# A change to a kernel

A Trainium2 kernel in raw Bass. Each change is traced through the code before it is run; then its result is given, and at the end why.

## The inputs

From the reference program:

~~~python
kernel_name = 'mk_adj_resnorm_d1_adj_r2_5f6a17'
_drawn_inputs = setup_inputs
def setup_inputs(seed: int=0):
    np.random.seed(seed)
    _w = jnp.asarray
    def _rec_inputs():
        import jax
        import jax.numpy as jnp
        _gk = jax.random.key(seed)
        x = -9.806e-05 + 1 * jax.random.normal(jax.random.fold_in(_gk, 1), (2048, 128), jnp.float32)
        _a = jax.random.bernoulli(jax.random.fold_in(_gk, 2), 0.00195312, (2048, 2048))
        _a = jnp.logical_or(_a, jnp.swapaxes(_a, -1, -2))
        _a = jnp.logical_or(_a, jnp.eye(2048, dtype=bool))
        _af = _a.astype(jnp.float32)
        _af = _af * jax.random.uniform(jax.random.fold_in(_gk, 3), (2048, 2048), jnp.float32, 0.05, 1)
        adj = _af
        return (x, adj)
    x, adj = _rec_inputs()
    def _L0_gnn_setup():
        import jax, jax.numpy as jnp
        import numpy as np
        N_NODE = 2048
        N_FEA_IN = 128
        N_FEA_OUT = 128
        key = jax.random.key(seed)
        k_x, k_a, k_w, k_att = jax.random.split(key, 4)
        stdv_w = 1.0 / np.sqrt(N_FEA_OUT)
        stdv_a = 1.0 / np.sqrt(2 * N_FEA_OUT)
        X = jax.random.normal(k_x, (N_NODE, N_FEA_IN), dtype=jnp.float32)
        A = jax.random.uniform(k_a, (N_NODE, N_NODE), dtype=jnp.float32)
        W = jax.random.uniform(k_w, (N_FEA_IN, N_FEA_OUT), minval=-stdv_w, maxval=stdv_w, dtype=jnp.float32)
        a = jax.random.uniform(k_att, (1, 2 * N_FEA_OUT), minval=-stdv_a, maxval=stdv_a, dtype=jnp.float32)
        return {'X': X, 'A': A, 'W': W, 'a': a}
    _L0_gnn_all = _L0_gnn_setup()
    _L0_gnn_in = {k: v for k, v in _L0_gnn_all.items() if k in ('W', 'a')}
    del _L0_gnn_all
    return {'x': x, 'adj': adj, 'L0_gnn_W': _L0_gnn_in['W'], 'L0_gnn_a': _L0_gnn_in['a']}
def setup_inputs(seed=0):
    import zlib
    import numpy as np
    out = dict(_drawn_inputs(seed))
    spreads = {}
    factors = {}
    for name, (base, spread) in spreads.items():
        noise = np.random.default_rng([zlib.crc32(name.encode()), seed]).standard_normal(out[name].shape)
        drawn = base * np.exp(spread * noise) if base else spread * noise
        out[name] = jnp.asarray(drawn.astype(out[name].dtype))
    for name, factor in factors.items():
        out[name] = (out[name] * factor).astype(out[name].dtype)
    return out
~~~

## The kernel

This version passes the check below. Parts that the changes do not touch are left out, as marked.

~~~python
import concourse.bass as bass
from concourse import mybir
from contextlib import ExitStack
import numpy as np
P = 128
W = 512
FEAT = 128
SLOPE = 0.01
EPS = 1e-5
TINY = 1e-18
NODES = 2048
# ... lines 12 to 22 stand in the diff
    q = np.arange(P)
    b = (q % 32) // NB
    cols = [np.where(b == 0, 1.0, SLOPE), np.where(b == 0, q % NB, -(q % NB)), 1.0 - b, -1.0 * b]
    rows = np.concatenate([np.arange(NB) + NB - 1.0, np.arange(NS) * 1.0, np.arange(NB) * P, np.arange(NB) * P + P - 1.0])
    cst = np.concatenate([np.stack(cols, 1), np.broadcast_to(rows, (P, rows.size))], 1).astype(np.float32)
    before = (q[:, None] < q[None, :]).astype(np.float32)
    ids = np.stack(np.broadcast_arrays(np.arange(NB)[None, :], q[:, None]), 2).astype(np.float32)
    return cst, before, ids
def graph_attention_layernorm(nc, xT, x, adjT, w, wT, a2, cst, before, ids, out):
    F32 = mybir.dt.float32
    F16 = mybir.dt.float16
# ... lines 34 to 39 left out
    N = NODES
    NC = N // W
    H = N // 2
    NG = 3
    ctx = ExitStack()
    with ctx:
        def sb(name, shape, dt=F32):
            return ctx.enter_context(nc.sbuf_tensor(name, shape, dt))
        def sem(name):
# ... lines 49 to 56 stand in the diff
        D = sb("D", [P, 2, NS, P], F16)
        xws = sb("xws", [P, N])
        tmp = sb("tmp", [P, N])
        wgt = sb("wgt", [P, N], F16)
        sums = sb("sums", [P, N], F16)
        E = sb("E", [P, 2, NB, R], F16)
        rcol = sb("rcol", [P, NB])
        ccol = sb("ccol", [P, NB])
        rs = sb("rs", [P, NB])
        cs = sb("cs", [P, NB])
        rank = sb("rank", [P, 2, NB])
        ranku = sb("ranku", [P, NB], U32)
        rest = sb("rest", [P, NB])
        perm = sb("perm", [P, 2, 3, NB], U32)
        onesb = sb("onesb", [P, 1], BF16)
        rslot = sb("rslot", [P, NS])
        cstt = sb("cstt", [P, 4 + NB + NS + 2 * NB])
        ident = sb("ident", [P, P])
        a2s = sb("a2s", [P, 2])
        shift = sb("shift", [P, NB])
        ebias = sb("ebias", [P, NB])
        split = sb("split", [P, 2, NB], U32)
        incl = sb("incl", [P, NB * NB])
        place = sb("place", [P, 2, NB])
        grp = sb("grp", [P, NB])
        sc = sb("sc", [P, 8])
        t16 = sb("t16", [P, 4, NB])
        eexp = sb("eexp", [P, 2, NB])
        steps = sb("steps", [P, 2, NS])
        lohi = sb("lohi", [P, 2, NB], I32)
        jk = sb("jk", [P, NS], I32)
        mask = sb("mask", [P, NB])
        epst = sb("epst", [P, 2])
        stats = sb("stats", [P, NB, 6])
        mv = sb("mv", [P, NB, 2])
        rstd = sb("rstd", [P, NB])
        xTs = tmp
        wTs = stage[:, N:N + FEAT]
        ws = stage[:, N + FEAT:N + 2 * FEAT]
        wa = stage[:, N + 2 * FEAT:N + 4 * FEAT].rearrange("p (i q) -> p i q", i=2)
        vals = xws[:, 0:5 * NB].bitcast(BF16).rearrange("p (i b v) -> p i b v", i=2, v=5)
        sorted5 = xws[:, 128:128 + 10 * NB].rearrange("p (i v b) -> p i v b", i=2, v=5)
        tie = xws[:, 384:384 + 3 * P // 2].bitcast(BF16).rearrange("p (i q) -> p i q", i=3)
        tri = xws[:, 640:640 + P]
        idt = xws[:, 768:768 + 2 * NB].rearrange("p (b v) -> p b v", v=2)
        less = xws[:, 800:864].bitcast(BF16)
        ones16 = xws[:, 864:928].bitcast(BF16)
        cmp3 = xws[:, 1024:1024 + NB * NB].rearrange("p (j b) -> p j b", j=NB)
        spread = xws[:, 1536:1536 + NB * NB]
        onesr = xws[:, 1792:1792 + P]
        flags = [D[:, :, :, :].rearrange("p a s j -> p (a s j)")[:, i * N:(i + 1) * N].bitcast(BF16) for i in range(3)]
        lowhot = flags[0].rearrange("p (b j) -> p b j", b=NB)
        hot = flags[2][:, 0:NB * NB]
        hot3 = hot.rearrange("p (m j) -> p m j", m=NB)
# ... lines 111 to 123 stand in the diff
        B16 = D[:, :, 0:NB, :]
        HT = rrow
        xs = stage[:, 0:N]
        y = crow[:, :].rearrange("p (b f) -> p b f", b=NB)
        d_xw = dram("d_xw", [N, FEAT])
# ... lines 129 to 151 stand in the diff
            return (tmp[:, o:o + (s1 - s0) * P], [D[:, d, s0:s1, :].rearrange("p s j -> p (s j)") for d in range(2)], s1)
        @block.sync
        def _(sp):
            sp.dma_start(wTs[:, :], wT).then_inc(S["in_w"], 16)
# ... lines 156 to 160 left out
            sp.dma_start(cstt[:, :], cst).then_inc(S["in_c"], 16)
            sp.wait_ge(S["xw_sb"], 1)
            sp.dma_start(d_xw.rearrange("(b p) f -> p b f", p=P), stage[:, 0:N].rearrange("p (b f) -> p b f", b=NB)
                         ).then_inc(S["xw_out"], 16)
            sp.wait_ge(S["bt_added"], NB * NC)
            sp.dma_start(xs.rearrange("p (b f) -> p b f", b=NB), x.rearrange("(b p) f -> p b f", p=P)).then_inc(S["x_in"], 16)
            sp.wait_ge(S["b_out"], 16 * NB)
            for g in range(2):
                sp.dma_start(Bs[:, g * N // 2:(g + 1) * N // 2].rearrange("p (b f) -> p b f", b=NB // 2),
# ... lines 170 to 176 left out
        def _(pool):
            nc.gpsimd.memset(ident[:, :], 1.0).then_inc(S["const"], 1)
            nc.gpsimd.memset(epst[:, 0:1], EPS).then_inc(S["const"], 1)
            nc.gpsimd.memset(epst[:, 1:2], TINY).then_inc(S["const"], 1)
            nc.gpsimd.memset(E[:, :, :, :], 0.0).then_inc(S["e_zero"], 1)
            pool.wait_ge(S["const"], 3)
            nc.gpsimd.affine_select(out=ident[:, :], in_=ident[:, :], compare_op=ALU.is_equal, fill=0.0, base=0,
                                    pattern=[[-1, P]], channel_multiplier=1).then_inc(S["const"], 1)
            nc.gpsimd.iota(ramp16[:, :], pattern=[[1, N]], base=0, channel_multiplier=0,
                           allow_small_or_imprecise_dtypes=True).then_inc(S["ramp"], 1)
            nc.gpsimd.memset(onesb[:, :], 1.0).then_inc(S["const"], 1)
# ... lines 188 to 228 stand in the diff
        def transpose_back(pe, c):
            pe.wait_ge(S["ht_sb"], c + 1)
            for b in range(4 * c, 4 * c + 4):
                mm = nc.tensor.transpose(num[c][:, (b % 4) * P:(b % 4 + 1) * P], HT[:, b * P:(b + 1) * P], ident[:, :])
            mm.then_inc(S["h_t"], 1)
        @block.tensor
        def _(pe):
            pe.wait_ge(S["in_w"], 32)
            nc.tensor.matmul(bt[0][:, 0:2], wTs[:, :], a2s[:, :], start=True, stop=True).then_inc(S["p_wa"], 1)
# ... lines 238 to 240 left out
            for i in (1, 0):
# ... lines 242 to 244 left out
                for c in range(NC):
                    nc.tensor.matmul(num[c], wa[:, i, :], xTs[:, c * W:(c + 1) * W], start=True, stop=True).then_inc(S["p_row"], 1)
                if i == 0:
                    pe.wait_ge(S["row_c"], 1)
                for b in range(NB):
# ... lines 250 to 252 left out
                    mm = nc.tensor.transpose(bt[2 + i][:, 32 * b:32 * b + 32], (rrow if i else crow)[0:32, b * P:(b + 1) * P],
                                             ident[0:32, 0:32])
                mm.then_inc(S["p_col"], 1)
            for b in range(NB):
                mm = nc.tensor.matmul(num[b // 4][:, (b % 4) * P:(b % 4 + 1) * P], xTs[:, b * P:(b + 1) * P], ws[:, :],
                                      start=True, stop=True)
            mm.then_inc(S["p_xw"], 1)
            pe.wait_ge(S["const"], 5)
            for b in range(NB):
                fl = flags[b % 3]
                pe.wait_ge(S["flags"], b + 1)
                for kb in range(NB):
                    nc.tensor.matmul(bt[0][:, kb:kb + 1], fl[:, kb * P:(kb + 1) * P], onesb[:, :],
                                     start=(b == 0 and kb == 0), stop=(b == NB - 1), skip_group_check=True)
                nc.tensor.matmul(bt[0][:, b:b + 1], tie[:, b % 3, :], onesb[:, :], start=False, stop=(b == NB - 1),
                                 skip_group_check=True).then_inc(S["flags_used"], 1)
            def place_sorted(i):
                pe.wait_ge(S["hots"], i + 1)
                for b in range(NB):
                    mm = nc.tensor.matmul(bt[1][:, 0:5 * NB], lowhot[:, b, :], moved[:, b, :, :].rearrange("p v h -> p (v h)"),
                                          start=(b == 0), stop=(b == NB - 1))
                mm.then_inc(S["p_place"], 1)
            place_sorted(0)
            pe.wait_ge(S["perm_r"], 1)
            nc.tensor.matmul(bt[0][:, 0:NB], onesr[0:1, :], rs[0:1, :], start=True, stop=True).then_inc(S["thr"], 1)
            pe.wait_ge(S["hot"], 1)
# ... lines 279 to 352 stand in the diff
                    transpose_back(pe, c - 1)
            transpose_back(pe, NC - 1)
        @block.scalar
        def _(act):
            nc.scalar.preload_act_table_set("natural_log_exp_and_others")
            for c in (0, 2):
                act.wait_ge(S["p_row"], c + 1)
                nc.scalar.copy(rrow[:, c * W:(c + 1) * W], num[c]).then_inc(S["r_even"], 1)
            act.wait_ge(S["p_row"], 2 * NC)
            nc.scalar.copy(crow[:, :], ps[:, 0:4, :].rearrange("p c w -> p (c w)")).then_inc(S["row_c"], 1)
            act.wait_ge(S["p_xw"], 1)
            nc.scalar.copy(stage[:, 0:N], ps[:, 0:4, :].rearrange("p c w -> p (c w)")).then_inc(S["xw_sb"], 1)
# ... lines 365 to 436 stand in the diff
                               Bs[:, g * N // 2:(g + 1) * N // 2]).then_inc(S["bhi_done"], 1)
            for c in range(NC):
                act.wait_ge(S["ht"], c + 1)
                nc.scalar.copy(HT[:, c * W:(c + 1) * W], bt[c]).then_inc(S["ht_sb"], 1)
            for c in range(NC):
                act.wait_ge(S["var"], c + 1)
                nc.scalar.activation(rstd[:, 4 * c:4 * c + 4], mv[:, 4 * c:4 * c + 4, 1], ACT.Sqrt, bias=epst[:, 0:1]
                                     ).then_inc(S["std"], 1)
        @block.vector
        def _(dve):
            chain = [0]
            def link(ins):
                chain[0] += 1
                ins.then_inc(S["v"], 1)
                dve.wait_ge(S["v"], chain[0])
            V = nc.vector
            dve.wait_ge(S["p_wa"], 1)
            V.tensor_copy(wa[:, :, :], bt[0][:, 0:2].unsqueeze(2).to_broadcast([P, 2, P])).then_inc(S["wa_sb"], 1)
            for c in (1, 3):
                dve.wait_ge(S["p_row"], c + 1)
                V.tensor_copy(rrow[:, c * W:(c + 1) * W], num[c]).then_inc(S["r_odd"], 1)
# ... lines 458 to 487 left out
            def fetch_places(i, out_col, done):
                dve.wait_ge(S["p_place"], i + 1)
                s5 = sorted5[:, i, :, :]
                link(V.tensor_copy(s5.rearrange("p v b -> p (v b)"), bt[1][:, 0:5 * NB]))
                link(V.scalar_tensor_tensor(rest[:, :], s5[:, 0, :], float(P), s5[:, 1, :], ALU.mult, ALU.add))
                V.tensor_scalar(perm[:, i, 0, :], rest[:, :], 2.0, None, ALU.mult)
                V.tensor_scalar(perm[:, i, 1, :], rest[:, :], 2.0, 1.0, ALU.mult, ALU.add)
                link(V.tensor_copy(perm[:, i, 2, :], rest[:, :]))
                link(V.tensor_tensor(rest[:, :], s5[:, 3, :], s5[:, 4, :], ALU.add))
                V.tensor_tensor(out_col[:, :], rest[:, :], s5[:, 2, :], ALU.add).then_inc(S[done], 1)
                dve.wait_ge(S[done], 1)
            dve.wait_ge(S["p_col"], 1)
            V.tensor_copy(rcol[:, :], bt[3][:, 0:W:W // NB]).then_inc(S["rcol_sb"], 1)
# ... lines 501 to 512 left out
            V.tensor_copy(ccol[:, :], bt[2][:, 0:W:W // NB]).then_inc(S["ccol_sb"], 1)
            V.tensor_reduce(sc[:, 2:3], crow[:, :], AX.X, ALU.max).then_inc(S["cmax"], 1)
# ... lines 515 to 523 left out
            V.tensor_scalar(sc[:, 1:2], sc[:, 7:8], -SLOPE, None, ALU.mult).then_inc(S["m_ready"], 1)
# ... lines 525 to 529 left out
            V.tensor_tensor(hot3, grp[:, :].unsqueeze(1).to_broadcast([P, NB, NB]),
                            ramp16[:, 0:NB].unsqueeze(2).to_broadcast([P, NB, NB]), ALU.is_equal).then_inc(S["hot"], 1)
# ... lines 532 to 538 left out
            dve.wait_ge(S["e_exp"], 2)
            dve.wait_ge(S["e_zero"], 1)
            Ef = [E[:, d, :, :].rearrange("p b r -> p (b r)") for d in range(2)]
            for d in range(2):
# ... lines 543 to 550 left out
                i.then_inc(S["e_ready"], 1)
                dve.wait_ge(S["e_ready"], d + 1)
            def staircase():
# ... lines 554 to 565 left out
                lo, hi = t16[:, 0, :], t16[:, 1, :]
# ... lines 567 to 572 left out
                V.tensor_scalar(mask[:, :], t16[:, 2, :], cstt[:, 1:2], None, ALU.is_gt).then_inc(S["mask_ready"], 1)
                dve.wait_ge(S["mask_ready"], 1)
            def staircase_slots():
                lo = t16[:, 0, :]
                link(V.tensor_tensor(t16[:, 2, :], cstt[:, 4:4 + NB], lo, ALU.subtract))
                s3 = tmp[:, 0:NS * NB].rearrange("p (s j) -> p s j", s=NS)
                ramp = cstt[:, 4 + NB:4 + NB + NS]
                link(V.tensor_tensor(s3, t16[:, 2, :].unsqueeze(1).to_broadcast([P, NS, NB]),
                                     ramp.unsqueeze(2).to_broadcast([P, NS, NB]), ALU.is_lt))
                link(V.tensor_reduce(steps[:, 0, :], s3, AX.X, ALU.add))
                link(V.tensor_scalar(steps[:, 0, :], steps[:, 0, :], float(NB - 1), None, ALU.min))
                link(V.tensor_tensor(steps[:, 1, :], steps[:, 0, :], ramp, ALU.subtract))
                link(V.tensor_scalar(steps[:, 1, :], steps[:, 1, :], float(NB - 1), 0.0, ALU.add, ALU.max))
                link(V.tensor_scalar(steps[:, 1, :], steps[:, 1, :], float(NB - 1), None, ALU.min))
                link(V.tensor_scalar(jk[:, :], steps[:, 0, :], float(P), None, ALU.mult))
                link(V.tensor_tensor(s3, steps[:, 1, :].unsqueeze(2).to_broadcast([P, NS, NB]),
                                     ramp[:, 0:NB].unsqueeze(1).to_broadcast([P, NS, NB]), ALU.is_equal))
                link(V.tensor_tensor(s3, s3, rs[:, :].unsqueeze(1).to_broadcast([P, NS, NB]), ALU.mult))
                V.tensor_reduce(rslot[:, :], s3, AX.X, ALU.add).then_inc(S["slots_ready"], 1)
            def leaky_relu(i):
                z, _, s1 = batch(i)
                dve.wait_ge(S["d_z"], s1)
                V.scalar_tensor_tensor(z, z, SLOPE, z, ALU.mult, ALU.max).then_inc(S["d_lz"], 1)
# ... lines 596 to 657 stand in the diff
                V.tensor_tensor(B16[:, 1, gb, :].rearrange("p b f -> p (b f)"), Bs[:, g * N // 2:(g + 1) * N // 2],
                                B16[:, 0, gb, :].rearrange("p b f -> p (b f)"), ALU.subtract).then_inc(S["blo_done"], 1)
            dve.wait_ge(S["x_in"], 16)
            dve.wait_ge(S["b_out"], 16 * NB)
            for c in range(NC):
# ... lines 663 to 665 left out
                link(V.tensor_tensor(yc, xs[:, c * W:(c + 1) * W], num[c], ALU.add))
                for b in blocks:
                    i = V.bn_stats(stats[:, b, :], y[:, b, :])
                link(i)
                for b in blocks:
                    i = V.bn_aggr(mv[:, b, :], stats[:, b, :])
# ... lines 672 to 681 left out
    cst, before, ids = constants()
# ... lines 683 to 699 left out
~~~

## The check

Each version is built for the chip and then run in the instruction-level simulator with its race detector on. The run must end, and the outputs must be finite and agree with the reference within bounds. A version can fail by a data race, a semaphore race, a deadlock, NaN or inf, wrong values, a read of memory that it has not written, or a refusal by the build. The simulator fills memory that was never written with NaN and refuses most reads of bytes that still belong to an earlier tile. The race detector takes semaphore waits and drains, with what follows from them, as order. Queue order serves between TensorE's matmuls and transposes, except in the row-tile case below; on another engine it does not order a compute instruction's write after an earlier compute instruction's read, whatever the distance. It also counts as data races, when nothing orders them, two engines on one PSUM bank and 32-partition quadrant, reads included; two matmuls from different row tiles of one tiling mode into one bank and quadrant; and two Pool instructions in which different Q7 cores both read or both write the same 16 partitions, the cores being counted from each operand's start partition. A wait on an engine's compute instruction covers its earlier compute instructions. Most reads of SBUF or PSUM bytes last written under another tensor's name are refused, padding included.

## Change 1, to the kernel above

~~~diff
--- before.py
+++ after.py
@@ -12,11 +12,11 @@
 NB = NODES // P
 NS = 2 * NB - 1
 BATCH = tuple((s, min(s + NB // 2, NS)) for s in range(0, NS, NB // 2))
-CROW = 4
-STAIR = 8
-XWG = 21
-LOS = 3
-LATE = 12
+CROW = 13
+LRING = 3
+LAG = 2
+XG = 4
+LATER = tuple((2 * t, 2 * t + 1) if t < 2 else (t + 2,) if t < 14 else () for t in range(NB))
 R = 96
 DSCALE = 8 * float(np.log(2.0))
 def constants():
@@ -49,8 +49,7 @@
             return ctx.enter_context(nc.semaphore(name))
         def dram(name, shape, dt=F32):
             return nc.dram_tensor(name, shape, dt, kind="Internal").ap()
-        Ahi = sb("Ahi", [P, NB, N], F16)
-        Alo = sb("Alo", [P, NB, N], F16)
+        A = sb("A", [P, 2, NB, 2, H], F16)
         stage = sb("stage", [P, NG * H])
         rrow = sb("rrow", [P, N])
         crow = sb("crow", [P, N])
@@ -111,13 +110,12 @@
         highhot = flags[2][:, NB * NB:2 * NB * NB].rearrange("p (b h) -> p b h", b=NB)
         moved = flags[1][:, 0:NB * 5 * NB].rearrange("p (b v h) -> p b v h", b=NB, v=5)
         ramp16 = wgt
-        late = [a[:, b, :].bitcast(F32) for b in range(LATE, NB) for a in (Alo, Ahi)]
-        ring = late[1:] + [stage[:, g * H:(g + 1) * H] for g in range(NG)] + late[:1]
-        RG = len(ring)
-        lz_t = [crow[:, i * W:(i + 1) * W] for i in range(2)]
-        r01 = [stage[:, 0:H], crow[:, H:N]]
-        L_t = [tmp[:, i * W:(i + 1) * W] for i in range(NC)]
-        att = [stage[:, (2 + i) * W:(3 + i) * W] for i in range(4)]
+        raw_late = [A[:, 1, b, :, :].rearrange("p a i -> p (a i)").bitcast(F32) for b in range(NB)]
+        raw = raw_late + raw_late[1:] + [tmp[:, H:N]]
+        lz = tmp[:, 0:H]
+        wx = stage[0:R, 0:N]
+        r01 = [crow[:, 0:H], crow[:, H:N]]
+        L_t = [stage[:, i * H:(i + 1) * H] for i in range(LRING)]
         BT = rrow
         Bn = crow
         Bs = xws
@@ -129,23 +127,29 @@
         d_b = dram("d_b", [N, FEAT])
         ps = ctx.enter_context(nc.psum_tensor("ps", [P, 8, W], F32))
         num = [ps[:, c, :] for c in range(NC)]
+        num2 = [ps[:, 2 * i:2 * i + 2, :].rearrange("p c w -> p (c w)") for i in range(2)]
+        sum_bank = [2, 3, 6, 7]
         bt = [ps[:, NC + c, :] for c in range(NC)]
         names = """in_w in_x in_c p_wa wa_sb p_row p_col r_even r_odd row_c rcol_sb ccol_sb p_xw xw_sb xw_out
             const ramp flags flags_used ranked_sb hots p_place perm_r perm_c thr hot p_pre cmax crow_t crow_sb
             slots_ready mask_ready hi_done lo_dve lo_pool e_zero e_ready p_sums sums_hi sums_sb
-            m_ready e_exp v d_z d_lz d_exp d_lo w_exp w_m w_hi w_lo xws_in r01_sb shift_sb num_ready
-            lz_ready sq_done ln_done sub_done exp_done att_ready bt_added bt_sb b_t b_sb b_out
+            m_ready e_exp v d_z d_lz d_exp d_lo w_exp w_m w_hi w_lo r01_sb shift_sb num_ready
+            lz_ready sq_done ln_done sub_done exp_done att_ready bt_added bt_sb b_t b_sb bt0_sb b_t0 b0_sb b_out
             b_in0 b_in1 bhi_done blo_done ht ht_sb h_t x_in var std y_ready stored""".split()
-        names += [f"g{i}" for i in range(RG)]
+        names += [f"g{i}" for i in range(NB)] + [f"xws_in{i}" for i in range(NB // XG)]
         S = {n: sem(n) for n in names}
         block = ctx.enter_context(nc.Block())
         def wait_lo(engine, n):
-            engine.wait_ge(S["lo_dve"], n + 1 - (n + 1) // LOS)
-            if n + 1 >= LOS:
-                engine.wait_ge(S["lo_pool"], (n + 1) // LOS)
-        def wait_vacated(engine, n, part):
-            if n // 2 >= LATE:
-                wait_lo(engine, n // 2 * 2 - (2 if part is Ahi else 3))
+            if n < NB:
+                engine.wait_ge(S["lo_dve"], n // 2 + 1)
+                if n:
+                    engine.wait_ge(S["lo_pool"], (n + 1) // 2)
+            else:
+                engine.wait_ge(S["lo_pool"], NB // 2)
+                engine.wait_ge(S["lo_dve"], n + 1 - NB // 2)
+        def low_part(engine, n):
+            h, b = divmod(n, NB)
+            return engine.tensor_tensor(A[:, h, b, 1, :], raw[n], A[:, h, b, 0, :], ALU.subtract)
         def batch(i):
             s0, s1 = BATCH[i]
             o = (i % 2) * (N // 2)
@@ -188,41 +192,43 @@
             pool.wait_ge(S["perm_r"], 1)
             rows = adjT.rearrange("k (h i) -> (k h) i", h=2)
             def fetch(n):
-                b, h = divmod(n, 2)
-                if n == RG - NG - 1:
-                    pool.wait_ge(S["xw_out"], 16)
-                if n >= RG:
-                    wait_lo(pool, n - RG)
+                h, b = divmod(n, NB)
+                if NB <= n < 2 * NB - 1:
+                    wait_lo(pool, b + 1)
+                if n == 2 * NB - 1:
+                    pool.wait_ge(S["d_lo"], len(BATCH))
                 nc.gpsimd.indirect_dma_start(
-                    out=ring[n % RG], out_offset=None, in_=rows,
-                    in_offset=bass.IndirectOffsetOnAxis(ap=perm[:, 0, h, b:b + 1], axis=0)).then_inc(S[f"g{n % RG}"], 16)
-            for n in range(RG):
+                    out=raw[n], out_offset=None, in_=rows,
+                    in_offset=bass.IndirectOffsetOnAxis(ap=perm[:, 0, h, b:b + 1], axis=0)).then_inc(S[f"g{b}"], 16)
+            for n in range(NB):
                 fetch(n)
-            for n in range(2 * NB):
-                b, h = divmod(n, 2)
-                if n % LOS == LOS - 1:
-                    pool.wait_ge(S["hi_done"], n + 1)
-                    wait_vacated(pool, n, Alo)
-                    nc.gpsimd.tensor_tensor(Alo[:, b, h * H:(h + 1) * H], ring[n % RG], Ahi[:, b, h * H:(h + 1) * H],
-                                            ALU.subtract).then_inc(S["lo_pool"], 1)
-                if n + RG < 2 * NB:
-                    fetch(n + RG)
-                if n == STAIR + 1:
-                    pool.wait_ge(S["mask_ready"], 1)
-                    pool.wait_ge(S["w_exp"], 1)
-                    w3 = tmp[0:R, :].rearrange("p (b j) -> p b j", b=NB)
-                    nc.gpsimd.tensor_tensor(w3, w3, mask[0:R, :].unsqueeze(2).to_broadcast([R, NB, P]), ALU.mult
-                                            ).then_inc(S["w_m"], 1)
-                if n == XWG:
-                    pool.wait_ge(S["perm_c"], 1)
-                if XWG <= n < XWG + NB // 2:
-                    for b in range(2 * (n - XWG), 2 * (n - XWG + 1)):
-                        nc.gpsimd.indirect_dma_start(
-                            out=xws[:, b * FEAT:(b + 1) * FEAT], out_offset=None, in_=d_xw,
-                            in_offset=bass.IndirectOffsetOnAxis(ap=perm[:, 1, 2, b:b + 1], axis=0)).then_inc(S["xws_in"], 16)
+            for n in range(1, NB, 2):
+                pool.wait_ge(S["hi_done"], n + 1)
+                low_part(nc.gpsimd, n).then_inc(S["lo_pool"], 1)
+            pool.wait_ge(S["mask_ready"], 1)
+            pool.wait_ge(S["w_exp"], 1)
+            w3 = wx.rearrange("p (b j) -> p b j", b=NB)
+            nc.gpsimd.tensor_tensor(w3, w3, mask[0:R, :].unsqueeze(2).to_broadcast([R, NB, P]), ALU.mult).then_inc(S["w_m"], 1)
+            pool.wait_ge(S["w_hi"], 1)
             for b in range(NB):
-                if b % 4 == 0:
-                    pool.wait_ge(S["b_sb"], b // 4 + 1)
+                pool.wait_ge(S[f"g{b}"], 16)
+            nc.gpsimd.tensor_tensor(wgt[64:R, :], wx[64:R, :], wgt[64:R, :], ALU.subtract).then_inc(S["w_lo"], 1)
+            fetch(NB)
+            fetch(NB + 1)
+            pool.wait_ge(S["perm_c"], 1)
+            pool.wait_ge(S["xw_out"], 16)
+            for g in range(NB // XG):
+                for b in range(g * XG, (g + 1) * XG):
+                    nc.gpsimd.indirect_dma_start(
+                        out=xws[:, b * FEAT:(b + 1) * FEAT], out_offset=None, in_=d_xw,
+                        in_offset=bass.IndirectOffsetOnAxis(ap=perm[:, 1, 2, b:b + 1], axis=0)).then_inc(S[f"xws_in{g}"], 16)
+                for n in range(NB + 2 + 4 * g, min(NB + 6 + 4 * g, 2 * NB)):
+                    fetch(n)
+            for b in range(NB):
+                if b == 0:
+                    pool.wait_ge(S["b0_sb"], 1)
+                if b >= NB // 2 and b % 4 == 0:
+                    pool.wait_ge(S["b_sb"], b // 4 - 1)
                 nc.gpsimd.indirect_dma_start(
                     out=d_b, out_offset=bass.IndirectOffsetOnAxis(ap=ranku[:, b:b + 1], axis=0),
                     in_=Bn[:, b * FEAT:(b + 1) * FEAT], in_offset=None).then_inc(S["b_out"], 16)
@@ -279,74 +285,86 @@
             nc.tensor.matmul(bt[2][:, 0:NB * NB], less[:, :], hot[:, :], start=True, stop=True)
             nc.tensor.matmul(bt[3][:, 0:NB * NB], ones16[:, :], hot[:, :], start=True, stop=True).then_inc(S["p_pre"], 1)
             pe.wait_ge(S["xw_sb"], 1)
-            for n in range(2 * NB):
-                if n == 1:
-                    place_sorted(1)
-                if n == CROW:
-                    pe.wait_ge(S["perm_c"], 1)
-                    for b in range(NB):
-                        mm = nc.tensor.matmul(bt[b // 4][:, (b % 4) * P:(b % 4 + 1) * P], cs[:, b:b + 1].to_broadcast([P, P]),
-                                              ident[:, :], start=True, stop=True)
-                    mm.then_inc(S["crow_t"], 1)
-                if n == 0:
-                    pe.wait_ge(S["e_ready"], 2)
-                b, h = divmod(n, 2)
+            place_sorted(1)
+            pe.wait_ge(S["perm_c"], 1)
+            for b in range(NB):
+                mm = nc.tensor.matmul(bt[b // 4][:, (b % 4) * P:(b % 4 + 1) * P], cs[:, b:b + 1].to_broadcast([P, P]),
+                                      ident[:, :], start=True, stop=True)
+            mm.then_inc(S["crow_t"], 1)
+            pe.wait_ge(S["e_ready"], 2)
+            def add_sums(n):
+                h, b = divmod(n, NB)
                 wait_lo(pe, n)
-                for c in (2 * h, 2 * h + 1):
-                    for i, (e, a) in enumerate(((0, Ahi), (0, Alo), (1, Ahi))):
-                        mm = nc.tensor.matmul(ps[0:R, c, :], E[:, e, b, :], a[:, b, c * W:(c + 1) * W],
+                for c in range(2):
+                    for i, (e, a) in enumerate(((0, 0), (0, 1), (1, 0))):
+                        mm = nc.tensor.matmul(ps[0:R, sum_bank[2 * h + c], :], E[:, e, b, :], A[:, h, b, a, c * W:(c + 1) * W],
                                               start=(b == 0 and i == 0), stop=(b == NB - 1 and i == 2))
                 if b == NB - 1:
                     mm.then_inc(S["p_sums"], 1)
-            def add_bt(t):
-                J, c = divmod(t, NC)
-                if c == 0:
-                    pe.wait_ge(S["xws_in"], 16 * NB)
-                pe.wait_ge(S["att_ready"], t + 1)
-                nc.tensor.matmul(bt[c], xws[:, J * FEAT:(J + 1) * FEAT], att[c], start=(J == 0), stop=(J == NB - 1)
-                                 ).then_inc(S["bt_added"], 1)
+            for n in range(NB):
+                add_sums(n)
+            pe.wait_ge(S["crow_sb"], 1)
             pe.wait_ge(S["w_lo"], 1)
             pe.wait_ge(S["d_lo"], len(BATCH))
-            LAG = 3
             HW = W // 2
-            def ends_of(J):
-                return (pe.value_load(lohi[0:1, 0, J:J + 1], min_val=0, max_val=NB - 1),
-                        pe.value_load(lohi[0:1, 1, J:J + 1], min_val=1, max_val=NB))
-            for J in range(NB):
-                lo, hi1 = ends_of(J)
-                for c in range(NC):
-                    t = J * NC + c
-                    if J == 0:
-                        pe.wait_ge(S["sums_sb"], c + 1)
-                    else:
-                        pe.wait_ge(S["att_ready"], t - NC + 1)
-                    o = c * W
-                    nc.tensor.matmul(num[c][:, 0:HW], wgt[0:R, J * P:(J + 1) * P], sums[0:R, o:o + HW],
+            def add_num(t):
+                h, J = divmod(t, NB)
+                bank = 2 * (t % 2)
+                if J == 0:
+                    pe.wait_ge(S["sums_sb"], 2 * h + 2)
+                if t >= 2:
+                    pe.wait_ge(S["att_ready"], t - 1)
+                lo = pe.value_load(lohi[0:1, 0, J:J + 1], min_val=0, max_val=NB - 1)
+                hi1 = pe.value_load(lohi[0:1, 1, J:J + 1], min_val=1, max_val=NB)
+                for c in range(2):
+                    o = h * H + c * W
+                    nc.tensor.matmul(num[bank + c][:, 0:HW], wgt[0:R, J * P:(J + 1) * P], sums[0:R, o:o + HW],
                                      start=True, stop=False, skip_group_check=True)
-                    with pe.Fori(lo, hi1) as k:
-                        slot = J + (NB - 1) - k
-                        for d, a in ((0, Ahi), (0, Alo), (1, Ahi)):
-                            nc.tensor.matmul(num[c], D[:, d, bass.ds(slot, 1), :], a[:, bass.ds(k, 1), o:o + W],
+                with pe.Fori(lo, hi1) as k:
+                    slot = J + (NB - 1) - k
+                    for d, a in ((0, 0), (0, 1), (1, 0)):
+                        for c in range(2):
+                            nc.tensor.matmul(num[bank + c], D[:, d, bass.ds(slot, 1), :], A[:, h, bass.ds(k, 1), a, c * W:(c + 1) * W],
                                              start=False, stop=False, skip_group_check=True)
-                    nc.tensor.matmul(num[c][:, HW:W], wgt[0:R, J * P:(J + 1) * P], sums[0:R, o + HW:o + W],
-                                     start=False, stop=True, skip_group_check=True).then_inc(S["num_ready"], 1)
-                    if t >= LAG:
-                        add_bt(t - LAG)
-            def transpose_b(c):
-                pe.wait_ge(S["bt_sb"], c + 1)
+                for c in range(2):
+                    o = h * H + c * W + HW
+                    mm = nc.tensor.matmul(num[bank + c][:, HW:W], wgt[0:R, J * P:(J + 1) * P], sums[0:R, o:o + HW],
+                                          start=False, stop=True, skip_group_check=True)
+                mm.then_inc(S["num_ready"], 1)
+            def add_bt(t):
+                h, J = divmod(t, NB)
+                if h == 0 and J % XG == 0:
+                    pe.wait_ge(S[f"xws_in{J // XG}"], 16 * XG)
+                pe.wait_ge(S["att_ready"], t + 1)
+                for c in range(2):
+                    nc.tensor.matmul(bt[2 * h + c], xws[:, J * FEAT:(J + 1) * FEAT], L_t[t % LRING][:, c * W:(c + 1) * W],
+                                     start=(J == 0), stop=(J == NB - 1)).then_inc(S["bt_added"], 1)
+            def transpose_b(c, to):
                 for b in range(4 * c, 4 * c + 4):
-                    mm = nc.tensor.transpose(num[c][:, (b % 4) * P:(b % 4 + 1) * P], BT[:, b * P:(b + 1) * P], ident[:, :])
-                mm.then_inc(S["b_t"], 1)
-            for c in range(NC - LAG, NC):
-                add_bt((NB - 1) * NC + c)
-                transpose_b(c - 1)
-            transpose_b(NC - 1)
+                    mm = nc.tensor.transpose(ps[:, to, (b % 4) * P:(b % 4 + 1) * P], BT[:, b * P:(b + 1) * P], ident[:, :])
+                return mm
+            for t in range(2 * NB):
+                add_num(t)
+                if 1 <= t <= NB:
+                    for b in LATER[t - 1]:
+                        add_sums(NB + b)
+                if t >= LAG:
+                    add_bt(t - LAG)
+                if t == NB + LAG + 1:
+                    pe.wait_ge(S["bt0_sb"], 1)
+                    transpose_b(0, NC)
+                    transpose_b(1, NC + 1).then_inc(S["b_t0"], 1)
+            for t in range(2 * NB - LAG, 2 * NB):
+                add_bt(t)
+            for c in (2, 3):
+                pe.wait_ge(S["bt_sb"], c - 1)
+                transpose_b(c, c - 2).then_inc(S["b_t"], 1)
             for c in range(NC):
                 for k in range(NB):
                     if c == 0 and k % (NB // 2) == 0:
                         pe.wait_ge(S["blo_done"], k // (NB // 2) + 1)
-                    for i, (d, a) in enumerate(((0, Ahi), (0, Alo), (1, Ahi))):
-                        mm = nc.tensor.matmul(bt[c], B16[:, d, k, :], a[:, k, c * W:(c + 1) * W],
+                    for i, (d, a) in enumerate(((0, 0), (0, 1), (1, 0))):
+                        mm = nc.tensor.matmul(bt[c], B16[:, d, k, :], A[:, c // 2, k, a, c % 2 * W:(c % 2 + 1) * W],
                                               start=(k == 0 and i == 0), stop=(k == NB - 1 and i == 2))
                 mm.then_inc(S["ht"], 1)
                 if c:
@@ -365,72 +383,90 @@
             act.wait_ge(S["m_ready"], 1)
             nc.scalar.activation(eexp[:, 0, :], rs[:, :], ACT.Exp, bias=sc[:, 0:1]).then_inc(S["e_exp"], 1)
             nc.scalar.activation(eexp[:, 1, :], rs[:, :], ACT.Exp, bias=sc[:, 1:2], scale=SLOPE).then_inc(S["e_exp"], 1)
-            for n in range(2 * NB):
-                b, h = divmod(n, 2)
-                act.wait_ge(S[f"g{n % RG}"], 16 * (n // RG + 1))
-                wait_vacated(act, n, Ahi)
-                nc.scalar.copy(Ahi[:, b, h * H:(h + 1) * H], ring[n % RG]).then_inc(S["hi_done"], 1)
+            def high_part(n):
+                h, b = divmod(n, NB)
+                act.wait_ge(S[f"g{b}"], 16 * (h + 1))
+                if h:
+                    wait_lo(act, n - 1 if b else 0)
+                nc.scalar.copy(A[:, h, b, 0, :], raw[n]).then_inc(S["hi_done"], 1)
+            for n in range(NB):
+                high_part(n)
                 if n == CROW:
                     act.wait_ge(S["cmax"], 1)
                     act.wait_ge(S["crow_t"], 1)
                     nc.scalar.copy(crow[:, :], ps[:, 4:8, :].rearrange("p c w -> p (c w)")).then_inc(S["crow_sb"], 1)
-                if n == STAIR + 1:
-                    act.wait_ge(S["slots_ready"], 1)
-                    nc.scalar.activation(tmp[0:R, :], crow[0:R, :], ACT.Exp, bias=sc[0:R, 6:7], scale=cstt[0:R, 0:1]
-                                         ).then_inc(S["w_exp"], 1)
-                    jc = nc.values_load_multi_w_load_instructions(
-                        jk[0:1, :], engines=[mybir.EngineType.Activation], min_val=0, max_val=(NB - 1) * P,
-                        skip_runtime_bounds_check_because="a multiple of 128 below N")[1]
-                if n == STAIR + 2:
-                    act.wait_ge(S["w_m"], 1)
-                    nc.scalar.copy(wgt[0:R, :], tmp[0:R, :]).then_inc(S["w_hi"], 1)
-                for i in range(len(BATCH)):
-                    z, _, s1 = batch(i)
-                    if n == STAIR + 3 + 2 * i:
-                        if i == 0:
-                            act.wait_ge(S["w_lo"], 1)
-                        if i >= 2:
-                            act.wait_ge(S["d_lo"], i - 1)
-                        for s in range(BATCH[i][0], s1):
-                            o = (s - BATCH[i][0]) * P
-                            nc.scalar.activation(z[:, o:o + P], crow[:, bass.ds(jc[s], P)], ACT.Identity, bias=rslot[:, s:s + 1]
-                                                 ).then_inc(S["d_z"], 1)
-                    if n == STAIR + 4 + 2 * i:
-                        act.wait_ge(S["d_lz"], i + 1)
-                        nc.scalar.activation(z, z, ACT.Exp, bias=sc[:, 5:6]).then_inc(S["d_exp"], 1)
-            for c in range(NC):
+            act.wait_ge(S["crow_sb"], 1)
+            act.wait_ge(S["slots_ready"], 1)
+            act.wait_ge(S["xw_out"], 16)
+            nc.scalar.activation(wx, crow[0:R, :], ACT.Exp, bias=sc[0:R, 6:7], scale=cstt[0:R, 0:1]).then_inc(S["w_exp"], 1)
+            jc = nc.values_load_multi_w_load_instructions(
+                jk[0:1, :], engines=[mybir.EngineType.Activation], min_val=0, max_val=(NB - 1) * P,
+                skip_runtime_bounds_check_because="a multiple of 128 below N")[1]
+            def den_logs(i):
+                z, _, s1 = batch(i)
+                if i >= 2:
+                    act.wait_ge(S["d_lo"], i - 1)
+                for s in range(BATCH[i][0], s1):
+                    o = (s - BATCH[i][0]) * P
+                    nc.scalar.activation(z[:, o:o + P], crow[:, bass.ds(jc[s], P)], ACT.Identity, bias=rslot[:, s:s + 1]
+                                         ).then_inc(S["d_z"], 1)
+            def den_exps(i):
+                z, (hi16, _), _ = batch(i)
+                act.wait_ge(S["d_lz"], i + 1)
+                nc.scalar.activation(hi16, z, ACT.Exp, bias=sc[:, 5:6])
+                nc.scalar.activation(z, z, ACT.Exp, bias=sc[:, 5:6]).then_inc(S["d_exp"], 1)
+            den_logs(0)
+            den_logs(1)
+            act.wait_ge(S["w_m"], 1)
+            nc.scalar.copy(wgt[0:R, :], wx).then_inc(S["w_hi"], 1)
+            den_exps(0)
+            den_exps(1)
+            for i in (2, 3):
+                den_logs(i)
+            for i in (2, 3):
+                den_exps(i)
+            def split_sums(c):
                 act.wait_ge(S["p_sums"], c // 2 + 1)
-                nc.scalar.copy(sums[0:R, c * W:(c + 1) * W], ps[0:R, c, :]).then_inc(S["sums_hi"], 1)
-            wait_lo(act, 2 * NB - 1)
+                nc.scalar.copy(sums[0:R, c * W:(c + 1) * W], ps[0:R, sum_bank[c], :]).then_inc(S["sums_hi"], 1)
+            for c in range(2):
+                split_sums(c)
             act.wait_ge(S["d_z"], NS)
             for h in range(2):
                 nc.scalar.mul(r01[h], rrow[:, h * H:(h + 1) * H], SLOPE).then_inc(S["r01_sb"], 1)
-            act.wait_ge(S["d_lo"], len(BATCH))
+            act.wait_ge(S["w_lo"], 1)
             act.wait_ge(S["shift_sb"], 2)
-            def exp_of(t):
-                J, c = divmod(t, NC)
+            for t in range(2 * NB):
+                h, J = divmod(t, NB)
+                L = L_t[t % LRING]
+                act.wait_ge(S["num_ready"], t + 1)
+                if t >= LRING:
+                    act.wait_ge(S["bt_added"], 2 * (t - LRING + 1))
+                nc.scalar.activation(L, num2[t % 2], ACT.Square, scale=1.0 / 256).then_inc(S["sq_done"], 1)
+                act.wait_ge(S["sq_done"], t + 1)
+                nc.scalar.activation(L, L, ACT.Ln, bias=epst[:, 1:2]).then_inc(S["ln_done"], 1)
+                if t == NB + LAG:
+                    act.wait_ge(S["bt_added"], 2 * NB)
+                    nc.scalar.activation(BT[:, 0:H], ps[:, NC:NC + 2, :].rearrange("p c w -> p (c w)"), ACT.Identity).then_inc(S["bt0_sb"], 1)
+                if t == NB + LAG + 2:
+                    act.wait_ge(S["b_t0"], 1)
+                    nc.scalar.activation(Bn[:, 0:H], ps[:, NC:NC + 2, :].rearrange("p c w -> p (c w)"), ACT.Identity).then_inc(S["b0_sb"], 1)
                 act.wait_ge(S["sub_done"], t + 1)
-                nc.scalar.activation(L_t[c], L_t[c], ACT.Exp, bias=ebias[:, J:J + 1]).then_inc(S["exp_done"], 1)
-            for t in range(NB * NC):
-                c = t % NC
-                act.wait_ge(S["num_ready"], t + 1)
-                if t >= NC:
-                    act.wait_ge(S["att_ready"], t - NC + 1)
-                nc.scalar.activation(L_t[c], num[c], ACT.Square, scale=1.0 / 256).then_inc(S["sq_done"], 1)
-                act.wait_ge(S["sq_done"], t + 1)
-                nc.scalar.activation(L_t[c], L_t[c], ACT.Ln, bias=epst[:, 1:2]).then_inc(S["ln_done"], 1)
-                if t:
-                    exp_of(t - 1)
-            exp_of(NB * NC - 1)
+                nc.scalar.activation(L, L, ACT.Exp, bias=ebias[:, J:J + 1]).then_inc(S["exp_done"], 1)
+                if h == 0:
+                    for b in LATER[J]:
+                        high_part(NB + b)
+                if t == NB - 1:
+                    for c in (2, 3):
+                        split_sums(c)
             def b_out(c):
-                act.wait_ge(S["b_t"], c + 1)
-                nc.scalar.activation(Bn[:, c * W:(c + 1) * W], num[c], ACT.Identity).then_inc(S["b_sb"], 1)
-            for c in range(NC):
-                act.wait_ge(S["bt_added"], (NB - 1) * NC + c + 1)
+                act.wait_ge(S["b_t"], c - 1)
+                nc.scalar.activation(Bn[:, c * W:(c + 1) * W], num[c - 2], ACT.Identity).then_inc(S["b_sb"], 1)
+            for c in (2, 3):
+                act.wait_ge(S["bt_added"], 2 * (2 * NB - 1) + c - 1)
                 nc.scalar.activation(BT[:, c * W:(c + 1) * W], bt[c], ACT.Identity).then_inc(S["bt_sb"], 1)
-                if c:
-                    b_out(c - 1)
-            b_out(NC - 1)
+                if c == 3:
+                    b_out(2)
+            b_out(3)
             for g in range(2):
                 act.wait_ge(S[f"b_in{g}"], 16)
                 nc.scalar.copy(B16[:, 0, g * NB // 2:(g + 1) * NB // 2, :].rearrange("p b f -> p (b f)"),
@@ -596,62 +632,62 @@
             def den_halves(i):
                 z, (hi16, lo16), _ = batch(i)
                 dve.wait_ge(S["d_exp"], i + 1)
-                link(V.tensor_copy(hi16, z))
                 V.tensor_tensor(lo16, z, hi16, ALU.subtract).then_inc(S["d_lo"], 1)
-            for n in range(2 * NB):
-                if n == 2:
-                    fetch_places(1, cs, "perm_c")
-                if n == STAIR:
-                    staircase()
-                if n == STAIR + 1:
-                    staircase_slots()
-                if n == STAIR + 3:
-                    dve.wait_ge(S["w_hi"], 1)
-                    V.tensor_tensor(wgt[64:R, :], tmp[64:R, :], wgt[64:R, :], ALU.subtract).then_inc(S["w_lo"], 1)
-                for i in range(len(BATCH)):
-                    if n == STAIR + 4 + 2 * i:
-                        leaky_relu(i)
-                    if n == STAIR + 5 + 2 * i:
-                        den_halves(i)
-                if n % LOS < LOS - 1:
-                    b, h = divmod(n, 2)
-                    dve.wait_ge(S["hi_done"], n + 1)
-                    wait_vacated(dve, n, Alo)
-                    V.tensor_tensor(Alo[:, b, h * H:(h + 1) * H], ring[n % RG], Ahi[:, b, h * H:(h + 1) * H],
-                                    ALU.subtract).then_inc(S["lo_dve"], 1)
-            for c in range(NC):
-                dve.wait_ge(S["sums_hi"], c + 1)
-                V.tensor_tensor(sums[32:64, c * W:(c + 1) * W], ps[32:64, c, :], sums[32:64, c * W:(c + 1) * W],
-                                ALU.subtract).then_inc(S["sums_sb"], 1)
+            def residual(n):
+                dve.wait_ge(S["hi_done"], n + 1)
+                low_part(V, n).then_inc(S["lo_dve"], 1)
+            fetch_places(1, cs, "perm_c")
+            staircase()
+            staircase_slots()
+            residual(0)
+            residual(2)
+            leaky_relu(0)
+            residual(4)
+            leaky_relu(1)
+            residual(6)
+            den_halves(0)
+            residual(8)
+            den_halves(1)
+            residual(10)
+            leaky_relu(2)
+            residual(12)
+            leaky_relu(3)
+            residual(14)
             V.tensor_scalar(shift[:, :], cs[:, :], SLOPE - 1.0, None, ALU.mult).then_inc(S["shift_sb"], 1)
             V.tensor_scalar(ebias[:, :], cs[:, :], sc[:, 4:5], None, ALU.add).then_inc(S["shift_sb"], 1)
+            den_halves(2)
+            den_halves(3)
+            def split_sums(c):
+                dve.wait_ge(S["sums_hi"], c + 1)
+                V.tensor_tensor(sums[32:64, c * W:(c + 1) * W], ps[32:64, sum_bank[c], :], sums[32:64, c * W:(c + 1) * W],
+                                ALU.subtract).then_inc(S["sums_sb"], 1)
+            for c in range(2):
+                split_sums(c)
             dve.wait_ge(S["shift_sb"], 2)
-            dve.wait_ge(S["d_z"], NS)
             def lz_of(t):
-                J, c = divmod(t, NC)
-                if t < NC:
-                    dve.wait_ge(S["r01_sb"], c // 2 + 1)
-                if t >= 2:
-                    dve.wait_ge(S["sub_done"], t - 1)
-                V.scalar_tensor_tensor(lz_t[t % 2], r01[c // 2][:, c % 2 * W:(c % 2 + 1) * W], shift[:, J:J + 1], rrow[:, c * W:(c + 1) * W],
+                h, J = divmod(t, NB)
+                if J == 0:
+                    dve.wait_ge(S["r01_sb"], h + 1)
+                V.scalar_tensor_tensor(lz, r01[h], shift[:, J:J + 1], rrow[:, h * H:(h + 1) * H],
                                        ALU.add, ALU.max).then_inc(S["lz_ready"], 1)
-            def att_of(t):
-                c = t % NC
-                dve.wait_ge(S["exp_done"], t + 1)
-                if t >= NC:
-                    dve.wait_ge(S["bt_added"], t - NC + 1)
-                V.scalar_tensor_tensor(att[c], num[c], 1.0 / 256, L_t[c], ALU.mult, ALU.mult).then_inc(S["att_ready"], 1)
+            dve.wait_ge(S["d_lo"], len(BATCH))
             lz_of(0)
-            for t in range(NB * NC):
-                c = t % NC
-                if t + 1 < NB * NC:
-                    lz_of(t + 1)
+            for t in range(2 * NB):
+                h, J = divmod(t, NB)
+                L = L_t[t % LRING]
                 dve.wait_ge(S["lz_ready"], t + 1)
                 dve.wait_ge(S["ln_done"], t + 1)
-                V.tensor_tensor(L_t[c], lz_t[t % 2], L_t[c], ALU.subtract).then_inc(S["sub_done"], 1)
-                if t:
-                    att_of(t - 1)
-            att_of(NB * NC - 1)
+                V.tensor_tensor(L, lz, L, ALU.subtract).then_inc(S["sub_done"], 1)
+                if t + 1 < 2 * NB:
+                    lz_of(t + 1)
+                dve.wait_ge(S["exp_done"], t + 1)
+                V.scalar_tensor_tensor(L, num2[t % 2], 1.0 / 256, L, ALU.mult, ALU.mult).then_inc(S["att_ready"], 1)
+                if h == 0:
+                    for b in LATER[J]:
+                        residual(NB + b)
+                if t == NB - 1:
+                    for c in (2, 3):
+                        split_sums(c)
             for g in range(2):
                 dve.wait_ge(S["bhi_done"], g + 1)
                 gb = slice(g * NB // 2, (g + 1) * NB // 2)
~~~

### Trace

Step 1. The hunks in order.
- Constants: CROW becomes 13; LRING, LAG, XG and LATER replace STAIR, XWG, LOS and LATE.
- `Ahi` and `Alo` become one `A [P,2,NB,2,H]` in F16.
- Views: `raw` is laid over A's second half plus `tmp[:,H:N]`; `lz` = `tmp[:,0:H]`; `wx` in stage; `r01` in crow; `L_t` in stage (three of 1024 columns).
- Semaphores: `g0..g15`, `xws_in0..3`, `bt0_sb`, `b_t0`, `b0_sb`; `wait_lo` rewritten, `low_part` added.
- Pool: new fetch order, odd residuals, the mask product, the low part of `wgt`, grouped xws gathers.
- PE: sums of half 0, then 32 steps of 1024 columns, the second half's sums interleaved, two early transposes.
- ACT: `high_part`, `den_logs`, `den_exps`, `split_sums`, a single loop over t.
- DVE: residuals, `den_halves` without its copy, a loop with one `lz`.

Step 2. Space. A takes 2·16·2·1024·2 = 131072 bytes, and Ahi plus Alo took 2·16·2048·2 = 131072. There is no growth in the printed tensors, so no sum is needed.

Step 3. Does `raw` get overwritten too early? `raw_late[b]` is 2048 F16, or 1024 F32. `raw[16+b]` is `raw_late[b+1]` for b up to 14, and `raw[31]` is `tmp[:,H:N]`. Fetch 16 runs `wait_lo(pool, 1)`: lo_dve>=1 and lo_pool>=1, so chunk 1 is consumed. Fetch 24 (b=8) waits for chunk 9: lo_dve>=5, lo_pool>=5, which counts evens 0..8 and odds 1..9. Fetch 31 waits `d_lo` 4, after which the odd batches have left `tmp[:,H:N]`. Then `high_part(16+b)` writes the first half of `raw_late[b]`, whose last reader is `low_part(15+b)`; `wait_lo(act, n-1)` covers it. `low_part(16+b)` follows `hi_done`, which carries the same order to DVE. For b=0, `wait_lo(act, 0)` covers chunk 0. The layout holds.

Step 4. Gather semaphores. `g{b}` receives 16 twice. Pool waits every `g{b}` to 16 before fetch 16, and fetch 16+b for b up to 14 follows chunk b+1's residual, hence ACT's own wait on `g{b}`; fetch 31 comes after fetch 30's `wait_lo(pool, 15)`. `xws_in{g}` receives 4·16 = 64 and PE waits `16 * XG` = 64. The counts agree.

Step 5. PE against PSUM. Half 0 sums use banks 2 and 3, half 1 sums use 6 and 7. `add_num(0)` waits sums_sb>=2, so banks 2 and 3 are free for t=1. LATER lists 0,1 / 2,3 / 4..15, sixteen in all; the last `add_sums(31)` is at t=14. ACT and DVE split banks 6 and 7 at t=15, `add_num(16)` waits sums_sb>=4, and `add_bt(16)` at t=18 first writes banks 6 and 7. Banks 4 and 5 are copied at t=18 after bt_added>=32, which `add_bt(15)` supplies at PE's t=17; the transposes at t=19 wait `bt0_sb`. `num2[t%2]` is reused under att_ready>=t-1. No bank conflict and no cycle appears here.

Step 6. The opening order. ACT's crow copy after chunk 13 waits `crow_t`; PE gives it after `perm_c`, and DVE gives `perm_c` before any residual. Pool's odd residuals need only `hi_done`. `w_exp`, `w_m`, `w_hi`, `w_lo` then follow in a line. The middle of `staircase` is left out and cannot be checked for waits. `leaky_relu(0)` needs 8 of `d_z`, which `den_logs(0)` supplies. No printed deadlock.

Step 7. `wx` in stage: ACT waits `xw_out` before writing, so the DMA out of stage has finished. Pool's subtract starts at partition 64, where the cores are counted differently from the product over 0..95, but Pool waits `w_hi`, which follows `w_m`. L later overwrites `wx` after ACT's wait on `w_lo`. Ordered.

Step 8. `den_exps` on ACT:
`nc.scalar.activation(hi16, z, ACT.Exp, bias=sc[:, 5:6])`
`nc.scalar.activation(z, z, ACT.Exp, bias=sc[:, 5:6]).then_inc(S["d_exp"], 1)`
Does anything order the second instruction's write of z after the first one's read of it? For i=0, z is `tmp[:,0:1024]`, read whole by the first and written whole by the second. The first has no increment and no wait stands between them. The earlier `d_lz` wait precedes both. The check states that queue order outside TensorE does not order a write after an earlier read. These two accesses are therefore unordered under that rule, on every schedule, in all four batches.

Step 9. The single `lz` on DVE. At t=0: `V.tensor_tensor(L, lz, L, ALU.subtract).then_inc(S["sub_done"], 1)` reads `tmp[:,0:1024]`, then `lz_of(1)` writes the same bytes. In `lz_of` the only wait is `r01_sb`, and only at J == 0. The removed form had two `lz_t` buffers and `if t >= 2: dve.wait_ge(S["sub_done"], t - 1)`; both are gone. The wait on `exp_done`, which would imply `sub_done`, comes after `lz_of(t + 1)`. For t=1 the same pair repeats, at t=15 the `r01_sb` wait at J=0 of the next half says nothing about the subtract, and t=30 is the last. So this is a second unordered write after read, 31 times.

Step 10. Remaining places. `att` is now written into L in place: DVE reads L after `exp_done`, and ACT rewrites that ring slot after bt_added>=2·(t-2), which follows PE's read. `BT[:,0:H]` over rrow at t=18 follows DVE's half-0 reads through earlier `sub_done` and `exp_done` links. `Bn[:,0:H]` over `r01[0]` is likewise late. `den_halves` reads hi16 and z after `d_exp`, and the wait on the second activation covers the first. Values look consistent: hi16 is the F16 rounding of the same Exp.

Step 11. Weighing. Arithmetic, counts and banks hold in the printed lines. Two same-engine overwrites have no semaphore: ACT's `z` in `den_exps`, met first, and DVE's `lz` in the main loop. Both are unordered on every schedule under the detector's stated rule, even though the numbers would probably come out right. The forecast is that the race detector reports a data race, first on `tmp` in `den_exps(0)`.

Verdict before the run: it fails with a data race (chance of passing: 5 in 100).

### Result

The version failed with a data race.

~~~text
RaceCondition: Serialization hazard (Pool instruction with Q7 core 0 reading SBUF partitions 64-79 then Pool instruction with Q7 core 4 reading SBUF partitions 64-79): the earlier instruction is Pool instruction #38 and engine Pool is only synchronized with Pool instructions through #37 when the current instruction issues; two Q7 cores both reading, or both writing, the same 16 SBUF partitions at the same time can corrupt data and hang the Pool engine (seen on trn2 hardware). Make the Pool engine wait for the earlier instruction's completion before it issues the current one.
Earlier instruction:
I-170 :  PL TensorTensor wait:S[g15]>=16 out=[dt.float16@wgt_set+131072:[[2048, 32], [1, 2048]]] in=[dt.float32@stage_set+196608:[[3072, 32], [1, 2048]], dt.float16@wgt_set+131072:[[2048, 32], [1, 2048]]] op=AluOpType.subtract  update:S[w_lo]++1
Current instruction:
I-175 :  PL DMACopy out=[dt.float32@A_set+17408:[[32768, 128], [1, 1024]]] in=[dt.float32@adjT_set:[[1024, 4096], [1, 1024]], dt.uint32@perm_set+16:[[96, 128], [1, 1]], R[Pool_last_index_173]] queue=qPoolDynamic mode=Copy oob_is_err=True cce_op=AluOpType.bypass single_packet=False ant_dge_precooked=False  update:S[g0]+=16
~~~

## Trying a fix

The message pairs two Pool instructions. I-170 is the subtract on `wgt[64:R, :]`: its operands start at partition 64, so its Q7 core 0 reads partitions 64-79. I-175, adding 16 to `g0`, is the gather of `fetch(NB)`; in it core 4 reads those partitions, `perm` spanning 128. The change moved the subtract to Pool. `w_hi` orders it after the mask product, but Pool never waits for `w_lo`; it is synchronized through #37 and the subtract is #38. A wait on `w_lo` before `fetch(NB)` is needed and covers every later gather. Other same-engine overwrites lack completion waits too, those of steps 8 and 9. `den_exps` gets a semaphore between its reads and write of `z`; `lz_of` needs `sub_done` for its single buffer.

~~~diff
--- before.py
+++ after.py
@@ -134,5 +134,5 @@
             const ramp flags flags_used ranked_sb hots p_place perm_r perm_c thr hot p_pre cmax crow_t crow_sb
             slots_ready mask_ready hi_done lo_dve lo_pool e_zero e_ready p_sums sums_hi sums_sb
-            m_ready e_exp v d_z d_lz d_exp d_lo w_exp w_m w_hi w_lo r01_sb shift_sb num_ready
+            m_ready e_exp v d_z d_lz d_hi d_exp d_lo w_exp w_m w_hi w_lo r01_sb shift_sb num_ready
             lz_ready sq_done ln_done sub_done exp_done att_ready bt_added bt_sb b_t b_sb bt0_sb b_t0 b0_sb b_out
             b_in0 b_in1 bhi_done blo_done ht ht_sb h_t x_in var std y_ready stored""".split()
@@ -214,4 +214,5 @@
                 pool.wait_ge(S[f"g{b}"], 16)
             nc.gpsimd.tensor_tensor(wgt[64:R, :], wx[64:R, :], wgt[64:R, :], ALU.subtract).then_inc(S["w_lo"], 1)
+            pool.wait_ge(S["w_lo"], 1)
             fetch(NB)
             fetch(NB + 1)
@@ -414,5 +415,6 @@
                 z, (hi16, _), _ = batch(i)
                 act.wait_ge(S["d_lz"], i + 1)
-                nc.scalar.activation(hi16, z, ACT.Exp, bias=sc[:, 5:6])
+                nc.scalar.activation(hi16, z, ACT.Exp, bias=sc[:, 5:6]).then_inc(S["d_hi"], 1)
+                act.wait_ge(S["d_hi"], i + 1)
                 nc.scalar.activation(z, z, ACT.Exp, bias=sc[:, 5:6]).then_inc(S["d_exp"], 1)
             den_logs(0)
@@ -669,4 +671,6 @@
                 if J == 0:
                     dve.wait_ge(S["r01_sb"], h + 1)
+                if t:
+                    dve.wait_ge(S["sub_done"], t)
                 V.scalar_tensor_tensor(lz, r01[h], shift[:, J:J + 1], rrow[:, h * H:(h + 1) * H],
                                        ALU.add, ALU.max).then_inc(S["lz_ready"], 1)
~~~

Pool now issues `fetch(NB)` only after the subtract has completed, so the two cores cannot both read partitions 64-79. `d_hi` reaches i + 1 before batch i rewrites `z`, and `sub_done` reaches t before `lz_of(t)` rewrites `lz`. Each wait is for an instruction issued earlier on the same engine, so no cycle arises. One semaphore is added. The remaining risk lies in the left-out lines, chiefly `staircase`, and in a further fault that the early stop hid. Chance of passing: 77 in 100.

The patched version passed the check.

The race of the two Pool instructions is gone; the patched version was not run on a chip. The wait on `w_lo` cures it: the gathers that follow the subtract now start after it has completed. The waits on `d_hi` and `sub_done` follow from the check's write-after-read rule, but no run shows their need. The change's layout and loops stay.

## Why change 1 failed

The deciding rule, in the check's text, forbids two Pool instructions in which different Q7 cores read the same 16 partitions without order, counting cores from each operand's start. Before change 1 this subtract ran on DVE, so no such pair arose. A chip is exposed too: the message records corruption and hangs on trn2, and the Trainium skill's GPSIMD page says consecutive Pool instructions are no barrier between cores.

The trace in hindsight. The outcome was forecast rightly, by another cause than the one reported. Step 7 noted the decisive operand, "Pool's subtract starts at partition 64", but compared it only with the mask product before it and closed with "Ordered"; the gather after it was not compared, and against that gather "Ordered" is false. The forecast in step 11, "first on `tmp` in `den_exps(0)`", is false: the report was Pool's.

The pairs of steps 8 and 9 are unordered by the check's stated rule, since neither pair had a wait between the read and the write. The first run reported neither, and the patched version orders both along with Pool's pair, so no run shows either race by itself. Step 6 left `staircase` open because lines were left out.

To carry over. When a Pool instruction is added or moved, count the cores of each operand from its own start partition and compare it with the Pool instructions before and after it, index reads of indirect DMAs included. Where different cores both read or both write the same 16 partitions, the later instruction needs a wait that covers the completion of the earlier one, or an explicit drain of Pool between them.
